# A change to a kernel

A Trainium2 kernel in raw Bass. Each change is traced through the code before it is run; then its result is given, and at the end why.

## The inputs

The reference program's inputs, by name, type and shape:

~~~text
L0_attn_x: float32 [32, 256, 128]
L0_attn_W_in: float32 [128, 512]
L0_attn_b_in: float32 [512]
L0_attn_conv_w: float32 [256, 1, 4]
L0_attn_conv_b: float32 [256]
L0_attn_W_xp: float32 [256, 32]
L0_attn_b_xp: float32 [32]
L0_attn_W_dt: float32 [256, 256]
L0_attn_b_dt: float32 [256]
L0_attn_A_log: float32 [256, 16]
L0_attn_D_skip: float32 [256]
L0_attn_W_out: float32 [256, 128]
L0_attn_b_out: float32 [128]
L0_attn_alpha: float32 [128]
L0_attn_beta: float32 [128]
L0_ffn_Wg: float32 [128, 8]
L0_ffn_W1: float32 [8, 128, 176]
L0_ffn_W2: float32 [8, 128, 176]
L0_ffn_W3: float32 [8, 176, 128]
L0_ffn_Ws1: float32 [128, 352]
L0_ffn_Ws2: float32 [128, 352]
L0_ffn_Ws3: float32 [352, 128]
~~~

## The kernel

This version passes the check below. Parts that the changes do not touch are left out, as marked.

~~~python
import math
from contextlib import ExitStack
import numpy as np
import concourse.bass as bass
from concourse import mybir
def macaron_kernel(nc, x, W_in, b_in, conv_w, conv_b, W_xp, b_xp, W_dt, b_dt, A_log, D_skip, W_out, b_out,
                   alpha, beta, Wg, W1, W2, W3, Ws1, Ws2, Ws3, out):
    F32, BF16, U32 = mybir.dt.float32, mybir.dt.bfloat16, mybir.dt.uint32
    ALU, ACT = mybir.AluOpType, mybir.ActivationFunctionType
    BATCH, LEN, C = x.shape
    E, _, H = W1.shape
    HS = Ws1.shape[1]
    DI = W_in.shape[1] // 2
    NS = A_log.shape[1]
    TAPS = conv_w.shape[2]
    P = 128
    NSEQ = 2
    TG = NSEQ * LEN
    TILES = TG // P
    G = BATCH // NSEQ
    HALVES = DI // P
    EH = E * H
    NCHUNK = -(-(EH + HS) // P)
    ECHUNK = EH // P
    LAST = EH + HS - (NCHUNK - 1) * P
    SLOTS = 2 * NS
    DI_TG = HALVES * TG
    PAD = TAPS - 1
    LN_EPS, STD_EPS = 1e-5, 1e-6
    PARTS = 3
    KP = 32 * PARTS
    ORDER = list(range(ECHUNK, NCHUNK)) + list(range(ECHUNK))
    def rows(j):
        return LAST if j == NCHUNK - 1 else P
    PLAN = {
        1: ["gate_y"], 2: ["outproj"], 3: ["x1n", "outT"], 4: ["resid"], 5: ["stats3"], 6: ["stats0"],
        7: ["ln_norm"], 8: ["norm0"], 11: ["stats1"], 12: ["norm1"], 13: ["xT1"], 14: ["xT0", "logits1"],
        15: ["route1"], 16: ["yT0", "addy0"], 17: ["stats2", "weights1"], 18: ["norm2", "wT1", "logits0"],
        19: ["route0", "xT2"], 20: ["in0"], 21: ["in1", "conv0a"], 22: ["in2", "conv0b", "conv1a"],
        23: ["in3", "conv1b"], 24: ["dt0", "weights0"], 25: ["dt1"], 26: ["xproj", "bcparts"],
        28: ["delta", "bcT"], 29: ["wT0"], 31: ["yT1", "addy1"],
    }
    UP0, UP1 = 0, 15
    DECAYS = {0: 2, 4: 4, 8: 6, 12: 8, 16: 10, 20: 12, 22: 14}
    MISC_ENTRY = ["xT0", "logits0", "wT0"]
    MISC_LEAD = ["yT0", "xT2", "in0", "in1", "in2", "in3", "dt0", "dt1", "xproj", "bcT"]
    MISC_TAIL = ["outproj", "outT", "xT1", "logits1", "wT1", "yT1"]
    def enters(k):
        return not isinstance(k, int) or 0 <= k + 2 < G
    def lead(k):
        return not isinstance(k, int) or 0 <= k + 1 < G
    def scans(k):
        return not isinstance(k, int) or 0 <= k < G
    def tail(k):
        return not isinstance(k, int) or k >= 1
    def misc_list(k):
        names = (enters(k) * MISC_ENTRY) + (lead(k) * MISC_LEAD) + (tail(k) * MISC_TAIL)
        return [n for s in range(SLOTS) for n in PLAN.get(s, []) if n in names]
    def before(k, names_of):
        if isinstance(k, int):
            return sum(len(names_of(i)) for i in range(-2, k))
        return sum(len(names_of(i)) for i in range(-2, 1)) + (k - 1) * len(names_of(1))
    def turn(k, name):
        return before(k, misc_list) + misc_list(k).index(name) + 1
    def turn_last(k, name):
        after = misc_list(k - 1 if isinstance(k, int) else 0)
        return before(k, misc_list) - (len(after) - 1 - after.index(name))
    def ffn_no(k, f):
        if isinstance(k, int) and k < 1:
            return k + 1
        if isinstance(k, int) and k >= G - 1:
            return 2 * (G - 1) + (k - (G - 1))
        return 2 * k + f
    def route_no(k, step):
        return ffn_no(k, 1) if step.endswith("1") else ffn_no(k + 1, 0)
    def fcount(k, f, per, n):
        return ffn_no(k, f) * per + n
    def f_parity(k, f):
        return ffn_no(k, f) % 2 if isinstance(k, int) else f
    def up_unit(k, slot):
        if UP0 <= slot < UP0 + NCHUNK and lead(k):
            return 0, slot - UP0
        if UP1 <= slot < UP1 + NCHUNK and tail(k):
            return 1, slot - UP1
        return None
    def gate_unit(k, slot):
        return up_unit(k, slot - 1) if slot else None
    def back_unit(k, slot):
        return up_unit(k, slot - 2) if slot > 1 else None
    def iterations(engine, body):
        body(-2, 0)
        body(-1, 1)
        body(0, 0)
        with engine.Fori(1, G - 3, 2) as k:
            body(k, 1)
            body(k + 1, 0)
        for k in range(G - 3, G + 1):
            body(k, k % 2)
    ctx = ExitStack()
    with ctx:
        def sb(name, shape, dt=F32):
            return ctx.enter_context(nc.sbuf_tensor(name, shape, dt))
        def pb(name, shape=(P, TG)):
            return ctx.enter_context(nc.psum_tensor(name, list(shape), F32))
        def sem(name):
            return ctx.enter_context(nc.semaphore(name))
        XS = 4
# ... lines 108 to 123 left out
        a_neg = sb("a_neg", [P, HALVES, NS])
        b_xp_b = sb("b_xp_b", [P, 2 * NS])
        alpha_b = sb("alpha_b", [P, C])
        beta_b = sb("beta_b", [P, C])
        ident = sb("ident", [P, P])
        ident_bf = sb("ident_bf", [P, P], BF16)
        sel_bc = sb("sel_bc", [KP, 2 * NS, P], BF16)
        sel_w = sb("sel_w", [KP, ECHUNK, P], BF16)
        pow_mhalf = sb("pow_mhalf", [P, TILES])
        pow_half = sb("pow_half", [P, TILES])
        pow_mone = sb("pow_mone", [P, TILES])
        ln_eps = sb("ln_eps", [P, TILES])
        std_eps = sb("std_eps", [P, TILES])
# ... lines 137 to 169 left out
        NSILU = 4
# ... lines 171 to 177 left out
        zs = [sb(f"zs{i}", [P, HALVES, TG]) for i in range(2)]
        dpre = sb("dpre", [P, HALVES, TG])
        dtmp = sb("dtmp", [P, HALVES, TG])
        delta = [sb(f"delta{i}", [P, HALVES, TG]) for i in range(2)]
        du = [sb(f"du{i}", [P, HALVES, TG]) for i in range(2)]
        bc = sb("bc", [P, TILES, 2 * NS])
        bcrem = sb("bcrem", [P, TILES, 2 * NS])
        bcrem2 = sb("bcrem2", [P, TILES, 2 * NS])
        bcparts = sb("bcparts", [P, TILES, KP], BF16)
        bcT = [sb(f"bcT{i}", [KP, TG], BF16) for i in range(2)]
        NA, NC = 4, 4
        decay = sb("decay", [P, NA, HALVES, NSEQ, LEN])
        dbx = sb("dbx", [P, 2, HALVES, TG])
        hist = sb("hist", [P, 2, HALVES, TG])
        crow = sb("crow", [P, NC, TG])
        prod = sb("prod", [P, 2, HALVES, TG])
        yacc = [sb(f"yacc{i}", [P, HALVES, TG]) for i in range(2)]
        yg = sb("yg", [P, HALVES, TG])
        oT = sb("oT", [P, TG])
        rtok = sb("rtok", [P, TILES, C])
        ps_h1 = [pb("ps_h1a"), pb("ps_h1b")]
        ps_h2 = [pb("ps_h2a"), pb("ps_h2b")]
        ps_wb, ps_y, ps_bc, ps_m = (pb(n) for n in ("ps_wb", "ps_y", "ps_bc", "ps_m"))
        consts_loaded = sem("consts_loaded")
        consts_made = sem("consts_made")
        a_exped = sem("a_exped")
        a_ready = sem("a_ready")
        pads_zero = sem("pads_zero")
        x_loaded = sem("x_loaded")
        x_stored = sem("x_stored")
        misc_full = sem("misc_full")
        misc_taken = sem("misc_taken")
# ... lines 210 to 217 left out
        wparts_ready = sem("wparts_ready")
        h1_full, h2_full, wb_full = sem("h1_full"), sem("h2_full"), sem("wb_full")
        silu_done, mid_done, gate_done, down_done = sem("silu_done"), sem("mid_done"), sem("gate_done"), sem("down_done")
        y_taken = sem("y_taken")
        xin_ready, conv_ready, xconv_ready = sem("xin_ready"), sem("conv_ready"), sem("xconv_ready")
        zs_ready, logterm_ready, softplus_chain = sem("zs_ready"), sem("logterm_ready"), sem("softplus_chain")
        delta_ready, du_ready, bcparts_ready = sem("delta_ready"), sem("du_ready"), sem("bcparts_ready")
        decay_ready, b_full, c_full, crow_ready = sem("decay_ready"), sem("b_full"), sem("c_full"), sem("crow_ready")
        dbx_done, scan_done, prod_done, acc_done = sem("dbx_done"), sem("scan_done"), sem("prod_done"), sem("acc_done")
        yg_ready = sem("yg_ready")
        ln_ready, ln_scaled, ln_shifted = sem("ln_ready"), sem("ln_scaled"), sem("ln_shifted")
        mamba_added = sem("mamba_added")
        dve_stats, dve_route, dve_conv, dve_bc, dve_fin = (sem(n) for n in (
            "dve_stats", "dve_route", "dve_conv", "dve_bc", "dve_fin"))
        class Chain:
            def __init__(self, engine, sem, per, number):
                self.engine, self.sem, self.per, self.at, self.n = engine, sem, per, number * per, 0
            def link(self, ins):
                self.n += 1
                ins.then_inc(self.sem, 1)
                self.engine.wait_ge(self.sem, self.at + self.n)
            def end(self):
                assert self.n == self.per, (self.n, self.per)
        N_CONSTS, N_MADE = 22, 23
        ROUTE_LINKS, FIN_LINKS = 12, 1
        NORM_LINKS = (3, 3, 3, 5)
        block = ctx.enter_context(nc.Block())
        @block.sync
        def _(sp):
            def load(g, slot):
                sp.dma_start(xres[:, slot, :, :],
                             x[bass.ds(g * NSEQ, NSEQ)].rearrange("b (t p) c -> p (b t) c", p=P)).then_inc(x_loaded, 16)
            def store(g, slot, k):
                sp.wait_ge(misc_taken, turn(k, "yT1"))
                sp.wait_ge(x_loaded, 16 * min(g + XS, G) if isinstance(k, int) else 16 * (g + XS))
                sp.dma_start(out[bass.ds(g * NSEQ, NSEQ)].rearrange("b (t p) c -> p (b t) c", p=P),
                             xres[:, slot, :, :]).then_inc(x_stored, 16)
                sp.wait_ge(x_stored, 16 * (g + 1))
            for g in range(XS):
                load(g, g)
                sp.wait_ge(x_loaded, 16 * (g + 1))
            with sp.Fori(1, G - XS + 1) as k:
                store(k - 1, (k - 1) % XS, k)
                load(k - 1 + XS, (k - 1) % XS)
            for k in range(G - XS + 1, G + 1):
                store(k - 1, (k - 1) % XS, k)
        @block.gpsimd
        def _(pool):
            made = 0
            def made_one(ins):
                nonlocal made
                made += 1
                ins.then_inc(consts_made, 1)
                pool.wait_ge(consts_made, made)
            made_one(nc.gpsimd.memset(ident[:], 0.0))
            made_one(nc.gpsimd.memset(ident_bf[:], 0.0))
            made_one(nc.gpsimd.memset(sel_bc[:], 0.0))
            made_one(nc.gpsimd.memset(sel_w[:], 1.0))
            made_one(nc.gpsimd.memset(pow_mhalf[:], -0.5))
            made_one(nc.gpsimd.memset(pow_half[:], 0.5))
            made_one(nc.gpsimd.memset(pow_mone[:], -1.0))
            made_one(nc.gpsimd.memset(ln_eps[:], LN_EPS))
            made_one(nc.gpsimd.memset(std_eps[:], STD_EPS))
            made_one(nc.gpsimd.memset(unbias[:], C / (C - 1)))
            made_one(nc.gpsimd.memset(euler[:], math.e))
            made_one(nc.gpsimd.iota(lanes[:], [[0, TILES * 2], [1, E]], base=0, channel_multiplier=0,
                                    allow_small_or_imprecise_dtypes=True))
            for m in (ident, ident_bf):
                made_one(nc.gpsimd.affine_select(out=m[:], in_=m[:], compare_op=ALU.not_equal, fill=1.0, base=0,
                                                 pattern=[[-1, P]], channel_multiplier=1))
            for q in range(PARTS):
                part = sel_bc[32 * q:32 * q + 32, :, :]
                made_one(nc.gpsimd.affine_select(out=part, in_=part, compare_op=ALU.not_equal, fill=1.0, base=0,
                                                 pattern=[[-1, 2 * NS], [0, P]], channel_multiplier=1))
                part = sel_w[32 * q:32 * q + 32, :, :]
                made_one(nc.gpsimd.affine_select(out=part, in_=part, compare_op=ALU.is_ge, fill=0.0, base=0,
                                                 pattern=[[P, ECHUNK], [1, P]], channel_multiplier=-H))
            for q in range(PARTS):
                part = sel_w[32 * q:32 * q + 32, :, :]
                made_one(nc.gpsimd.affine_select(out=part, in_=part, compare_op=ALU.is_ge, fill=0.0, base=H - 1,
                                                 pattern=[[-P, ECHUNK], [-1, P]], channel_multiplier=H))
            NORMS = {"stats0": 0, "stats1": 1, "stats2": 2, "stats3": 3}
            def norms_list(k):
                there = {"stats0": enters(k), "stats1": tail(k), "stats2": lead(k), "stats3": tail(k)}
                return [n for s in range(SLOTS) for n in PLAN.get(s, []) if there.get(n)
                        for _ in range(NORM_LINKS[NORMS[n]])]
            def norm_at(k, step):
                return before(k, norms_list) + norms_list(k).index(step)
# ... lines 306 to 325 left out
            def body(k, odd):
                nxt = 1 - odd
                behind = (k - 1) % XS if tail(k) else 0
                for slot in range(SLOTS):
                    for step in PLAN.get(slot, []):
                        if step == "stats0" and enters(k):
                            scale_and_bias(k, step, mv[0], ln_eps, rstd[0][:], nbias[0][:], k + 3)
                        elif step == "stats1" and tail(k):
                            scale_and_bias(k, step, mv[1], ln_eps, rstd[1][:], nbias[1][:], k)
                        elif step == "stats2" and lead(k):
                            scale_and_bias(k, step, mv1[:, nxt, :, :], ln_eps, rstd1[:, nxt, :],
                                           nbias1[:, nxt, :], k + 2)
                        elif step == "stats3" and tail(k):
                            scale_and_bias(k, step, mvr, unbias, stdr[:, 2, :], nbiasr[:], k)
                        elif (step == "route0" and enters(k)) or (step == "route1" and tail(k)):
                            n = route_no(k, step) + 1
                            pool.wait_ge(top_ready, n)
                            nc.gpsimd.tensor_tensor(drop[:], top[:, :, 1], top[:, :, 0], ALU.subtract
                                                    ).then_inc(drop_ready, 1)
                            pool.wait_ge(drop_ready, n)
                            nc.gpsimd.tensor_tensor(edrop[:], euler[:], drop[:], ALU.pow).then_inc(edrop_ready, 1)
                        elif step == "ln_norm" and tail(k):
                            pool.wait_ge(ln_ready, k)
                            nc.gpsimd.tensor_tensor(rtok[:], rtok[:], alpha_b[:].unsqueeze(1).to_broadcast(
                                [P, TILES, C]), ALU.mult).then_inc(ln_scaled, 1)
                            pool.wait_ge(ln_scaled, k)
                            nc.gpsimd.tensor_tensor(rtok[:], rtok[:], beta_b[:].unsqueeze(1).to_broadcast(
                                [P, TILES, C]), ALU.add).then_inc(ln_shifted, 1)
                            pool.wait_ge(ln_shifted, k)
                            nc.gpsimd.tensor_tensor(xres[:, behind, :, :], xres[:, behind, :, :], rtok[:], ALU.add
                                                    ).then_inc(mamba_added, 1)
                    if scans(k) and slot % 2 == 0:
                        s = slot // 2
                        c_all = crow[:, s % NC, :].unsqueeze(1).to_broadcast([P, HALVES, TG])
                        pool.wait_ge(scan_done, NS * k + s + 1)
                        pool.wait_ge(crow_ready, NS * k + s + 1)
                        if s == 0:
                            nc.gpsimd.tensor_tensor(yacc[odd][:], hist[:, s % 2, :, :], c_all, ALU.mult
                                                    ).then_inc(prod_done, 1)
                        else:
                            if s > 2 or not isinstance(k, int) or k > 0:
                                pool.wait_ge(acc_done, (NS - 1) * k + s - 2 + (s == 1))
                            nc.gpsimd.tensor_tensor(prod[:, s % 2, :, :], hist[:, s % 2, :, :], c_all, ALU.mult
                                                    ).then_inc(prod_done, 1)
                        if s > 1:
                            accumulate(k, odd, s - 1)
                        if s == NS - 1:
                            accumulate(k, odd, s)
            def accumulate(k, odd, s):
                pool.wait_ge(prod_done, NS * k + s + 1)
                if s > 1:
                    pool.wait_ge(acc_done, (NS - 1) * k + s - 1)
                nc.gpsimd.tensor_tensor(yacc[odd][:], yacc[odd][:], prod[:, s % 2, :, :], ALU.add
                                        ).then_inc(acc_done, 1)
            iterations(pool, body)
        @block.scalar
        def _(act):
            n_const = 0
            def const(dst, src):
                nonlocal n_const
                n_const += 1
                act.dma_start(dst, src).then_inc(consts_loaded, 16)
# ... lines 388 to 415 left out
            def take(k, name):
                act.wait_ge(misc_full, turn(k, name))
            def plain_wait():
                act.wait_ge(pads_zero, 5)
            def normalise(dst, src, bias, inv):
                for t in range(TILES):
                    ins = nc.scalar.activation(dst[:, t, :], src[:, t, :], ACT.Identity, bias=bias[:, t:t + 1],
                                               scale=inv[:, t:t + 1])
                return ins
            def decays(g, par, states):
                for s in states:
                    if s >= NA or not isinstance(g, int) or g > 0:
                        act.wait_ge(scan_done, NS * g + s - NA + 1)
                    if s == 0:
                        act.wait_ge(delta_ready, g + 1)
                    for half in range(HALVES):
                        d = delta[par][:, half, :].rearrange("p (b t) -> p b t", b=NSEQ)
                        ins = nc.scalar.activation(decay[:, s % NA, half, :, 1:LEN], d[:, :, 1:LEN], ACT.Exp,
                                                   scale=a_neg[:, half, s:s + 1])
                    ins.then_inc(decay_ready, 1)
            def copy_c(g, s):
                act.wait_ge(c_full, NS * g + s + 1)
                if s >= NC or not isinstance(g, int) or g > 0:
                    act.wait_ge(prod_done, NS * g + s - NC + 1)
                nc.scalar.activation(crow[:, s % NC, :], ps_bc[:], ACT.Copy).then_inc(crow_ready, 1)
            def body(k, odd):
                nxt = 1 - odd
                entering, ahead, behind = (k + 2) % XS, (k + 1) % XS, (k - 1) % XS if tail(k) else 0
                for slot in range(SLOTS):
                    if slot == SLOTS - 2 and lead(k):
                        copy_c(k + 1, 0)
                    elif slot % 2 == 0 and scans(k) and slot < SLOTS - 2:
                        copy_c(k, slot // 2 + 1)
                    if "dt1" in PLAN.get(slot - 1, []) and lead(k):
                        act.wait_ge(softplus_chain, (HALVES + 1) * (k + 2))
                        nc.scalar.activation(dtmp[:], dtmp[:], ACT.Ln, bias=1.0).then_inc(logterm_ready, 1)
                    u = up_unit(k, slot)
                    if u is not None:
                        f, pos = u
                        r = rows(ORDER[pos])
                        n = fcount(k, f, NCHUNK, pos)
                        act.wait_ge(h1_full, n + 1)
                        if not isinstance(n, int) or n >= NSILU:
                            act.wait_ge(gate_done, n - NSILU + 1)
                        place = (pos + NCHUNK * f_parity(k, f)) % NSILU
                        nc.scalar.activation(silu[0:r, place, :], ps_h1[pos % 2][0:r, :],
                                             ACT.Silu).then_inc(silu_done, 1)
                    for step in PLAN.get(slot, []):
# ... lines 464 to 479 left out
                        elif step == "x1n" and tail(k):
                            plain_wait()
                            act.wait_ge(nbias_ready[2], k)
                            if not isinstance(k, int) or k > 1:
                                act.wait_ge(mamba_added, k - 1)
                            normalise(rtok, xres[:, behind, :, :], nbias1[:, nxt, :], rstd1[:, nxt, :]
                                      ).then_inc(x1n_ready, 1)
                        elif step == "ln_norm" and tail(k):
                            act.wait_ge(nbias_ready[3], k)
                            normalise(rtok, rtok, nbiasr, stdr[:, 2, :]).then_inc(ln_ready, 1)
                        elif step == "wT0" and enters(k) or step == "wT1" and tail(k):
                            take(k, step)
                            nc.scalar.activation(wT[int(step[2])][:], ps_m[0:KP, 0:TG // 2].bitcast(BF16),
                                                 ACT.Copy).then_inc(misc_taken, 1)
                        elif step == "bcT" and lead(k):
                            take(k, step)
                            nc.scalar.activation(bcT[nxt][:], ps_m[0:KP, 0:TG // 2].bitcast(BF16),
                                                 ACT.Copy).then_inc(misc_taken, 1)
                        elif step == "yT0" and lead(k) or step == "yT1" and tail(k):
                            f = int(step[2])
                            act.wait_ge(down_done, fcount(k, f, NCHUNK, NCHUNK))
                            nc.scalar.activation(yT[f][:], ps_y[:], ACT.Copy).then_inc(y_taken, 1)
                        elif step == "outproj" and tail(k):
                            take(k, step)
                            nc.scalar.activation(oT[:], ps_m[:], ACT.Identity,
                                                 bias=b_out_c[:, 0:1]).then_inc(misc_taken, 1)
                        elif step in ("in0", "in1") and lead(k):
                            half = int(step[2])
                            take(k, step)
                            nc.scalar.activation(xin[:, half, :, PAD:PAD + LEN],
                                                 ps_m[:].rearrange("p (b t) -> p b t", b=NSEQ), ACT.Identity,
                                                 bias=b_in_c[:, half:half + 1]).then_inc(misc_taken, 1)
                        elif step in ("in2", "in3") and lead(k):
                            half = int(step[2]) - HALVES
# ... lines 514 to 523 left out
                        elif step in ("dt0", "dt1") and lead(k):
# ... lines 525 to 528 left out
                            nc.scalar.activation(dpre[:, half, :], ps_m[:], ACT.Identity,
                                                 bias=b_dt_c[:, half:half + 1]).then_inc(misc_taken, 1)
                            if half == HALVES - 1:
                                act.wait_ge(softplus_chain, (HALVES + 1) * (k + 2) - 1)
                                nc.scalar.activation(dtmp[:], dtmp[:], ACT.Exp, scale=-1.0
                                                     ).then_inc(softplus_chain, 1)
# ... lines 535 to 538 left out
            iterations(act, body)
        @block.vector
        def _(dve):
            nc.vector.memset(xin[:, :, :, 0:PAD], 0.0).then_inc(pads_zero, 1)
            nc.vector.memset(decay[:, :, :, :, 0:1], 0.0).then_inc(pads_zero, 1)
            nc.vector.memset(wparts[:], 0.0).then_inc(pads_zero, 1)
            nc.vector.memset(bcparts[:], 0.0).then_inc(pads_zero, 1)
            dve.wait_ge(a_exped, 1)
            nc.vector.tensor_scalar(a_neg[:], a_exp[:], -1.0, None, ALU.mult).then_inc(a_ready, 1)
            nc.vector.memset(mid[:], 0.0).then_inc(pads_zero, 1)
            dve.wait_ge(consts_loaded, 16 * N_CONSTS)
            dve.wait_ge(consts_made, N_MADE)
            dve.wait_ge(pads_zero, 5)
            def plain_wait():
                dve.wait_ge(pads_zero, 5)
            def statistics(src, which, agg, number):
                chain = Chain(dve, dve_stats, 1, number)
                for t in range(TILES):
                    ins = nc.vector.bn_stats(bnst[:, which, t, :], src[:, t, :])
                chain.link(ins)
                chain.end()
                nc.vector.memset(carrier[:], 0.0)
                for t in range(TILES):
                    ins = nc.vector.bn_aggr(agg[:, t, :], bnst[:, which, t, :])
                ins.then_inc(mv_ready[which], 1)
            STATS = {"stats0": 0, "stats1": 1, "stats2": 2, "stats3": 3}
            def stats_list(k):
                there = {"stats0": enters(k), "stats1": tail(k), "stats2": lead(k), "stats3": tail(k)}
                return [STATS[n] for s in range(SLOTS) for n in PLAN.get(s, []) if there.get(n)]
            def stats_no(k, which):
                return before(k, stats_list) + stats_list(k).index(which)
            def split(chain, whole, rem, rem2, parts, width):
                hi, md, lo = (parts[:, :, 32 * q:32 * q + width] for q in range(PARTS))
                chain.link(nc.vector.tensor_copy(hi, whole))
                chain.link(nc.vector.tensor_tensor(rem, whole, hi, ALU.subtract))
                chain.link(nc.vector.tensor_copy(md, rem))
                chain.link(nc.vector.tensor_tensor(rem2, rem, md, ALU.subtract))
                return nc.vector.tensor_copy(lo, rem2)
            route_chain = conv_chain = conv_last = None
            def input_term(g, par, s):
                dve.wait_ge(b_full, NS * g + s + 1)
                if s == 0:
                    dve.wait_ge(du_ready, g + 1)
                nc.vector.tensor_tensor(dbx[:, s % 2, :, :], du[par][:],
                                        ps_bc[:].unsqueeze(1).to_broadcast([P, HALVES, TG]), ALU.mult
                                        ).then_inc(dbx_done, 1)
            def body(k, odd):
# ... lines 586 to 588 left out
                for slot in range(SLOTS):
# ... lines 590 to 628 left out
                    for step in PLAN.get(slot, []):
# ... lines 630 to 704 left out
                        elif step == "delta" and lead(k):
                            dve.wait_ge(logterm_ready, k + 2)
                            nc.vector.scalar_tensor_tensor(delta[nxt][:], dpre[:], 0.0, dtmp[:], ALU.max, ALU.add
                                                           ).then_inc(delta_ready, 1)
                            dve.wait_ge(delta_ready, k + 2)
                            nc.vector.tensor_tensor(du[nxt][:], delta[nxt][:], xconv[nxt][:], ALU.mult
                                                    ).then_inc(du_ready, 1)
                        elif step == "bcparts" and lead(k):
                            dve.wait_ge(misc_full, turn(k, "xproj"))
                            nc.vector.tensor_tensor(
                                bc[:], ps_m[:, 0:TILES * 2 * NS].rearrange("p (t n) -> p t n", t=TILES),
                                b_xp_b[:].unsqueeze(1).to_broadcast([P, TILES, 2 * NS]), ALU.add
                            ).then_inc(misc_taken, 1)
                            dve.wait_ge(misc_taken, turn(k, "xproj"))
                            chain = Chain(dve, dve_bc, 4, k + 1)
                            split(chain, bc[:], bcrem[:], bcrem2[:], bcparts, 2 * NS).then_inc(bcparts_ready, 1)
                            chain.end()
                        elif step == "gate_y" and tail(k):
                            dve.wait_ge(acc_done, (NS - 1) * k)
                            chain = Chain(dve, dve_fin, FIN_LINKS, k - 1)
                            for half in range(HALVES):
                                ins = nc.vector.scalar_tensor_tensor(yg[:, half, :], xconv[nxt][:, half, :],
                                                                     d_c[:, half:half + 1], yacc[nxt][:, half, :],
                                                                     ALU.mult, ALU.add)
                            chain.link(ins)
                            nc.vector.tensor_tensor(yg[:], yg[:], zs[nxt][:], ALU.mult).then_inc(yg_ready, 1)
                            chain.end()
                        elif step == "resid" and tail(k):
                            dve.wait_ge(x1n_ready, k)
                            dve.wait_ge(misc_full, turn(k, "outT"))
                            r2 = rtok[:].rearrange("p t c -> p (t c)")
                            nc.vector.tensor_tensor(r2, r2, ps_m[:], ALU.add).then_inc(misc_taken, 1)
                        elif step == "stats3" and tail(k):
                            plain_wait()
                            dve.wait_ge(misc_taken, turn(k, "outT"))
                            statistics(rtok, 3, mvr, stats_no(k, 3))
            iterations(dve, body)
        @block.tensor
        def _(pe):
            pe.wait_ge(consts_loaded, 16 * N_CONSTS)
            pe.wait_ge(consts_made, N_MADE)
            def claim(k, name):
                n = turn(k, name) - 1
                if not isinstance(n, int) or n > 0:
                    pe.wait_ge(misc_taken, n)
            def to_rows(src, width, idn, dst):
                for t in range(TILES):
                    ins = nc.tensor.transpose(dst[0:width, t * P:(t + 1) * P], src[:, t, :] if len(src.shape) == 3
                                              else src[:, t * P:(t + 1) * P], idn[:])
                return ins
            def row_c(g, par, s):
                if s or not isinstance(g, int) or g > 0:
                    pe.wait_ge(dbx_done, NS * g + s)
                nc.tensor.matmul(ps_bc[:], sel_bc[:, NS + s, :], bcT[par][:], start=True, stop=True
                                 ).then_inc(c_full, 1)
            def row_b(g, par, s):
                pe.wait_ge(crow_ready, NS * g + s + 1)
                nc.tensor.matmul(ps_bc[:], sel_bc[:, s, :], bcT[par][:], start=True, stop=True).then_inc(b_full, 1)
            def body(k, odd):
                nxt = 1 - odd
                for slot in range(SLOTS):
                    if slot == SLOTS - 2 and lead(k):
                        pe.wait_ge(misc_taken, turn(k, "bcT"))
                        row_c(k + 1, nxt, 0)
                    elif slot == SLOTS - 1 and lead(k):
                        row_b(k + 1, nxt, 0)
                    elif scans(k) and slot < SLOTS - 2:
                        (row_b if slot % 2 else row_c)(k, odd, slot // 2 + 1)
                    g = gate_unit(k, slot)
                    if g is not None and ORDER[g[1]] < ECHUNK:
                        f, pos = g
                        if ORDER[pos] == 0:
                            pe.wait_ge(misc_taken, turn(k, "wT1") if f else turn_last(k, "wT0"))
                        pe.wait_ge(gate_done, fcount(k, f, NCHUNK, pos))
                        nc.tensor.matmul(ps_wb[:], sel_w[:, ORDER[pos], :], wT[f][:], start=True, stop=True
                                         ).then_inc(wb_full, 1)
                    u = up_unit(k, slot)
                    if u is not None:
# ... lines 783 to 786 left out
                        if pos == 0:
                            pe.wait_ge(misc_taken, turn(k, "xT1") if f else turn_last(k, "xT0"))
                        if not isinstance(n, int) or n >= 2:
                            pe.wait_ge(silu_done, n - 1)
# ... lines 791 to 807 left out
                    for step in PLAN.get(slot, []):
                        if step == "xT0" and enters(k) or step == "xT1" and tail(k) or step == "xT2" and lead(k):
                            f = int(step[2])
                            pe.wait_ge(norm_ready[f], (k + 3, k, k + 2)[f])
                            claim(k, step)
                            to_rows(xn[f], P, ident, ps_m).then_inc(misc_full, 1)
                        elif step == "logits0" and enters(k) or step == "logits1" and tail(k):
                            f = int(step[6])
                            claim(k, step)
                            for t in range(TILES):
                                ins = nc.tensor.matmul(ps_m[:, t * E:(t + 1) * E], xnT[f][:, t * P:(t + 1) * P],
                                                       wg[:], start=True, stop=True)
                            ins.then_inc(misc_full, 1)
                        elif step == "wT0" and enters(k) or step == "wT1" and tail(k):
                            pe.wait_ge(wparts_ready, route_no(k, step) + 1)
                            claim(k, step)
                            to_rows(wparts, KP, ident_bf, ps_m[:, 0:TG // 2].bitcast(BF16)).then_inc(misc_full, 1)
                        elif step == "bcT" and lead(k):
                            pe.wait_ge(bcparts_ready, k + 2)
                            claim(k, step)
                            to_rows(bcparts, KP, ident_bf, ps_m[:, 0:TG // 2].bitcast(BF16)).then_inc(misc_full, 1)
                        elif step == "yT0" and lead(k) or step == "yT1" and tail(k):
                            f = int(step[2])
                            pe.wait_ge(y_taken, ffn_no(k, f) + 1)
                            claim(k, step)
                            to_rows(yT[f], P, ident, ps_m).then_inc(misc_full, 1)
                        elif step in ("in0", "in1", "in2", "in3") and lead(k):
                            c = int(step[2])
                            claim(k, step)
                            nc.tensor.matmul(ps_m[:], w_in[:, c * P:(c + 1) * P], xnT[2][:], start=True, stop=True
                                             ).then_inc(misc_full, 1)
                        elif step in ("dt0", "dt1") and lead(k):
                            c = int(step[2])
                            pe.wait_ge(xconv_ready, HALVES * (k + 2))
                            claim(k, step)
                            for half in range(HALVES):
# ... lines 844 to 867 left out
_INS = ["x", "W_in", "b_in", "conv_w", "conv_b", "W_xp", "b_xp", "W_dt", "b_dt", "A_log", "D_skip", "W_out", "b_out",
        "alpha", "beta"]
_FFN = ["Wg", "W1", "W2", "W3", "Ws1", "Ws2", "Ws3"]
def kernel(**inputs):
# ... lines 872 to 875 left out
    for name in [f"L0_attn_{n}" for n in _INS] + [f"L0_ffn_{n}" for n in _FFN]:
        a = np.ascontiguousarray(inputs[name])
        arrays[name] = a
        args.append(nc.dram_tensor(name, a.shape, mybir.dt.from_np(a.dtype), kind="ExternalInput").ap())
    shape = arrays["L0_attn_x"].shape
    out = nc.dram_tensor("out", shape, mybir.dt.float32, kind="ExternalOutput").ap()
# ... lines 882 to 885 left out
~~~

## The check

Each version is built for the chip and then run in the instruction-level simulator with its race detector on. The run must end, and the outputs must be finite and agree with the reference within bounds. A version can fail by a data race, a semaphore race, a deadlock, NaN or inf, wrong values, a read of memory that it has not written, or a refusal by the build. The simulator fills memory that was never written with NaN and refuses most reads of bytes that still belong to an earlier tile.

## Change 1, to the kernel above

~~~diff
--- before.py
+++ after.py
@@ -37,13 +37,13 @@
         7: ["ln_norm"], 8: ["norm0"], 11: ["stats1"], 12: ["norm1"], 13: ["xT1"], 14: ["xT0", "logits1"],
         15: ["route1"], 16: ["yT0", "addy0"], 17: ["stats2", "weights1"], 18: ["norm2", "wT1", "logits0"],
         19: ["route0", "xT2"], 20: ["in0"], 21: ["in1", "conv0a"], 22: ["in2", "conv0b", "conv1a"],
-        23: ["in3", "conv1b"], 24: ["dt0", "weights0"], 25: ["dt1"], 26: ["xproj", "bcparts"],
-        28: ["delta", "bcT"], 29: ["wT0"], 31: ["yT1", "addy1"],
+        23: ["in3", "conv1b"], 24: ["dt0", "weights0"], 25: ["dt1"], 26: ["xproj", "bparts"],
+        27: ["cT"], 28: ["delta", "bT"], 29: ["wT0"], 31: ["yT1", "addy1"],
     }
     UP0, UP1 = 0, 15
     DECAYS = {0: 2, 4: 4, 8: 6, 12: 8, 16: 10, 20: 12, 22: 14}
     MISC_ENTRY = ["xT0", "logits0", "wT0"]
-    MISC_LEAD = ["yT0", "xT2", "in0", "in1", "in2", "in3", "dt0", "dt1", "xproj", "bcT"]
+    MISC_LEAD = ["yT0", "xT2", "in0", "in1", "in2", "in3", "dt0", "dt1", "xproj", "cT", "bT"]
     MISC_TAIL = ["outproj", "outT", "xT1", "logits1", "wT1", "yT1"]
     def enters(k):
         return not isinstance(k, int) or 0 <= k + 2 < G
@@ -127,7 +127,7 @@
         beta_b = sb("beta_b", [P, C])
         ident = sb("ident", [P, P])
         ident_bf = sb("ident_bf", [P, P], BF16)
-        sel_bc = sb("sel_bc", [KP, 2 * NS, P], BF16)
+        sel_b = sb("sel_b", [KP, NS, P], BF16)
         sel_w = sb("sel_w", [KP, ECHUNK, P], BF16)
         pow_mhalf = sb("pow_mhalf", [P, TILES])
         pow_half = sb("pow_half", [P, TILES])
@@ -181,10 +181,11 @@
         delta = [sb(f"delta{i}", [P, HALVES, TG]) for i in range(2)]
         du = [sb(f"du{i}", [P, HALVES, TG]) for i in range(2)]
         bc = sb("bc", [P, TILES, 2 * NS])
-        bcrem = sb("bcrem", [P, TILES, 2 * NS])
-        bcrem2 = sb("bcrem2", [P, TILES, 2 * NS])
-        bcparts = sb("bcparts", [P, TILES, KP], BF16)
-        bcT = [sb(f"bcT{i}", [KP, TG], BF16) for i in range(2)]
+        brem = sb("brem", [P, TILES, NS])
+        brem2 = sb("brem2", [P, TILES, NS])
+        bparts = sb("bparts", [P, TILES, KP], BF16)
+        bT = [sb(f"bT{i}", [KP, TG], BF16) for i in range(2)]
+        cT = sb("cT", [NS, TG])
         NA, NC = 4, 4
         decay = sb("decay", [P, NA, HALVES, NSEQ, LEN])
         dbx = sb("dbx", [P, 2, HALVES, TG])
@@ -195,6 +196,7 @@
         yg = sb("yg", [P, HALVES, TG])
         oT = sb("oT", [P, TG])
         rtok = sb("rtok", [P, TILES, C])
+        c_rows = nc.dram_tensor("c_rows", [2, NS, TG], F32)
         ps_h1 = [pb("ps_h1a"), pb("ps_h1b")]
         ps_h2 = [pb("ps_h2a"), pb("ps_h2b")]
         ps_wb, ps_y, ps_bc, ps_m = (pb(n) for n in ("ps_wb", "ps_y", "ps_bc", "ps_m"))
@@ -221,8 +223,10 @@
         y_taken = sem("y_taken")
         xin_ready, conv_ready, xconv_ready = sem("xin_ready"), sem("conv_ready"), sem("xconv_ready")
         zs_ready, logterm_ready, softplus_chain = sem("zs_ready"), sem("logterm_ready"), sem("softplus_chain")
-        delta_ready, du_ready, bcparts_ready = sem("delta_ready"), sem("du_ready"), sem("bcparts_ready")
-        decay_ready, b_full, c_full, crow_ready = sem("decay_ready"), sem("b_full"), sem("c_full"), sem("crow_ready")
+        delta_ready, du_ready, bparts_ready = sem("delta_ready"), sem("du_ready"), sem("bparts_ready")
+        decay_ready, b_full = sem("decay_ready"), sem("b_full")
+        crow_ready = [sem(f"crow_ready{i}") for i in range(2)]
+        c_stored = sem("c_stored")
         dbx_done, scan_done, prod_done, acc_done = sem("dbx_done"), sem("scan_done"), sem("prod_done"), sem("acc_done")
         yg_ready = sem("yg_ready")
         ln_ready, ln_scaled, ln_shifted = sem("ln_ready"), sem("ln_scaled"), sem("ln_shifted")
@@ -253,14 +257,35 @@
                 sp.dma_start(out[bass.ds(g * NSEQ, NSEQ)].rearrange("b (t p) c -> p (b t) c", p=P),
                              xres[:, slot, :, :]).then_inc(x_stored, 16)
                 sp.wait_ge(x_stored, 16 * (g + 1))
+            def rows_c(g, par, p):
+                if p > 1 or not isinstance(g, int) or g > 0:
+                    sp.wait_ge(prod_done, NS * g + 2 * p - 2)
+                if p == 0:
+                    sp.wait_ge(misc_taken, turn(g - 1, "cT"))
+                    sp.dma_start(c_rows[par, :, :], cT[:]).then_inc(c_stored, 16)
+                    sp.wait_ge(c_stored, 16 * (g + 1))
+                sp.dma_start(crow[:, (p % 2) * 2:(p % 2) * 2 + 2, :],
+                             c_rows[par, 2 * p:2 * p + 2, :].partition_broadcast(P)).then_inc(crow_ready[p % 2], 16)
+            def body(k, odd):
+                if scans(k):
+                    for p in range(1, NS // 2):
+                        rows_c(k, odd, p)
+                if lead(k):
+                    rows_c(k + 1, 1 - odd, 0)
+                if tail(k):
+                    store(k - 1, (k - 1) % XS, k)
+                    if not isinstance(k, int) or k - 1 + XS < G:
+                        load(k - 1 + XS, (k - 1) % XS)
             for g in range(XS):
                 load(g, g)
                 sp.wait_ge(x_loaded, 16 * (g + 1))
-            with sp.Fori(1, G - XS + 1) as k:
-                store(k - 1, (k - 1) % XS, k)
-                load(k - 1 + XS, (k - 1) % XS)
-            for k in range(G - XS + 1, G + 1):
-                store(k - 1, (k - 1) % XS, k)
+            body(-1, 1)
+            body(0, 0)
+            with sp.Fori(1, G - XS - 1, 2) as k:
+                body(k, 1)
+                body(k + 1, 0)
+            for k in range(G - XS - 1, G + 1):
+                body(k, k % 2)
         @block.gpsimd
         def _(pool):
             made = 0
@@ -271,7 +296,7 @@
                 pool.wait_ge(consts_made, made)
             made_one(nc.gpsimd.memset(ident[:], 0.0))
             made_one(nc.gpsimd.memset(ident_bf[:], 0.0))
-            made_one(nc.gpsimd.memset(sel_bc[:], 0.0))
+            made_one(nc.gpsimd.memset(sel_b[:], 0.0))
             made_one(nc.gpsimd.memset(sel_w[:], 1.0))
             made_one(nc.gpsimd.memset(pow_mhalf[:], -0.5))
             made_one(nc.gpsimd.memset(pow_half[:], 0.5))
@@ -286,9 +311,9 @@
                 made_one(nc.gpsimd.affine_select(out=m[:], in_=m[:], compare_op=ALU.not_equal, fill=1.0, base=0,
                                                  pattern=[[-1, P]], channel_multiplier=1))
             for q in range(PARTS):
-                part = sel_bc[32 * q:32 * q + 32, :, :]
+                part = sel_b[32 * q:32 * q + 32, :, :]
                 made_one(nc.gpsimd.affine_select(out=part, in_=part, compare_op=ALU.not_equal, fill=1.0, base=0,
-                                                 pattern=[[-1, 2 * NS], [0, P]], channel_multiplier=1))
+                                                 pattern=[[-1, NS], [0, P]], channel_multiplier=1))
                 part = sel_w[32 * q:32 * q + 32, :, :]
                 made_one(nc.gpsimd.affine_select(out=part, in_=part, compare_op=ALU.is_ge, fill=0.0, base=0,
                                                  pattern=[[P, ECHUNK], [1, P]], channel_multiplier=-H))
@@ -358,7 +383,8 @@
                         s = slot // 2
                         c_all = crow[:, s % NC, :].unsqueeze(1).to_broadcast([P, HALVES, TG])
                         pool.wait_ge(scan_done, NS * k + s + 1)
-                        pool.wait_ge(crow_ready, NS * k + s + 1)
+                        if s % 2 == 0:
+                            pool.wait_ge(crow_ready[s // 2 % 2], 16 * (NS // 4 * k + s // 4 + 1))
                         if s == 0:
                             nc.gpsimd.tensor_tensor(yacc[odd][:], hist[:, s % 2, :, :], c_all, ALU.mult
                                                     ).then_inc(prod_done, 1)
@@ -433,19 +459,10 @@
                         ins = nc.scalar.activation(decay[:, s % NA, half, :, 1:LEN], d[:, :, 1:LEN], ACT.Exp,
                                                    scale=a_neg[:, half, s:s + 1])
                     ins.then_inc(decay_ready, 1)
-            def copy_c(g, s):
-                act.wait_ge(c_full, NS * g + s + 1)
-                if s >= NC or not isinstance(g, int) or g > 0:
-                    act.wait_ge(prod_done, NS * g + s - NC + 1)
-                nc.scalar.activation(crow[:, s % NC, :], ps_bc[:], ACT.Copy).then_inc(crow_ready, 1)
             def body(k, odd):
                 nxt = 1 - odd
                 entering, ahead, behind = (k + 2) % XS, (k + 1) % XS, (k - 1) % XS if tail(k) else 0
                 for slot in range(SLOTS):
-                    if slot == SLOTS - 2 and lead(k):
-                        copy_c(k + 1, 0)
-                    elif slot % 2 == 0 and scans(k) and slot < SLOTS - 2:
-                        copy_c(k, slot // 2 + 1)
                     if "dt1" in PLAN.get(slot - 1, []) and lead(k):
                         act.wait_ge(softplus_chain, (HALVES + 1) * (k + 2))
                         nc.scalar.activation(dtmp[:], dtmp[:], ACT.Ln, bias=1.0).then_inc(logterm_ready, 1)
@@ -491,9 +508,12 @@
                             take(k, step)
                             nc.scalar.activation(wT[int(step[2])][:], ps_m[0:KP, 0:TG // 2].bitcast(BF16),
                                                  ACT.Copy).then_inc(misc_taken, 1)
-                        elif step == "bcT" and lead(k):
+                        elif step == "cT" and lead(k):
                             take(k, step)
-                            nc.scalar.activation(bcT[nxt][:], ps_m[0:KP, 0:TG // 2].bitcast(BF16),
+                            nc.scalar.activation(cT[:], ps_m[0:NS, :], ACT.Copy).then_inc(misc_taken, 1)
+                        elif step == "bT" and lead(k):
+                            take(k, step)
+                            nc.scalar.activation(bT[nxt][:], ps_m[0:KP, 0:TG // 2].bitcast(BF16),
                                                  ACT.Copy).then_inc(misc_taken, 1)
                         elif step == "yT0" and lead(k) or step == "yT1" and tail(k):
                             f = int(step[2])
@@ -542,7 +562,7 @@
             nc.vector.memset(xin[:, :, :, 0:PAD], 0.0).then_inc(pads_zero, 1)
             nc.vector.memset(decay[:, :, :, :, 0:1], 0.0).then_inc(pads_zero, 1)
             nc.vector.memset(wparts[:], 0.0).then_inc(pads_zero, 1)
-            nc.vector.memset(bcparts[:], 0.0).then_inc(pads_zero, 1)
+            nc.vector.memset(bparts[:], 0.0).then_inc(pads_zero, 1)
             dve.wait_ge(a_exped, 1)
             nc.vector.tensor_scalar(a_neg[:], a_exp[:], -1.0, None, ALU.mult).then_inc(a_ready, 1)
             nc.vector.memset(mid[:], 0.0).then_inc(pads_zero, 1)
@@ -709,7 +729,7 @@
                             dve.wait_ge(delta_ready, k + 2)
                             nc.vector.tensor_tensor(du[nxt][:], delta[nxt][:], xconv[nxt][:], ALU.mult
                                                     ).then_inc(du_ready, 1)
-                        elif step == "bcparts" and lead(k):
+                        elif step == "bparts" and lead(k):
                             dve.wait_ge(misc_full, turn(k, "xproj"))
                             nc.vector.tensor_tensor(
                                 bc[:], ps_m[:, 0:TILES * 2 * NS].rearrange("p (t n) -> p t n", t=TILES),
@@ -717,7 +737,7 @@
                             ).then_inc(misc_taken, 1)
                             dve.wait_ge(misc_taken, turn(k, "xproj"))
                             chain = Chain(dve, dve_bc, 4, k + 1)
-                            split(chain, bc[:], bcrem[:], bcrem2[:], bcparts, 2 * NS).then_inc(bcparts_ready, 1)
+                            split(chain, bc[:, :, 0:NS], brem[:], brem2[:], bparts, NS).then_inc(bparts_ready, 1)
                             chain.end()
                         elif step == "gate_y" and tail(k):
                             dve.wait_ge(acc_done, (NS - 1) * k)
@@ -752,24 +772,18 @@
                     ins = nc.tensor.transpose(dst[0:width, t * P:(t + 1) * P], src[:, t, :] if len(src.shape) == 3
                                               else src[:, t * P:(t + 1) * P], idn[:])
                 return ins
-            def row_c(g, par, s):
+            def row_b(g, par, s):
                 if s or not isinstance(g, int) or g > 0:
                     pe.wait_ge(dbx_done, NS * g + s)
-                nc.tensor.matmul(ps_bc[:], sel_bc[:, NS + s, :], bcT[par][:], start=True, stop=True
-                                 ).then_inc(c_full, 1)
-            def row_b(g, par, s):
-                pe.wait_ge(crow_ready, NS * g + s + 1)
-                nc.tensor.matmul(ps_bc[:], sel_bc[:, s, :], bcT[par][:], start=True, stop=True).then_inc(b_full, 1)
+                nc.tensor.matmul(ps_bc[:], sel_b[:, s, :], bT[par][:], start=True, stop=True).then_inc(b_full, 1)
             def body(k, odd):
                 nxt = 1 - odd
                 for slot in range(SLOTS):
                     if slot == SLOTS - 2 and lead(k):
-                        pe.wait_ge(misc_taken, turn(k, "bcT"))
-                        row_c(k + 1, nxt, 0)
-                    elif slot == SLOTS - 1 and lead(k):
+                        pe.wait_ge(misc_taken, turn(k, "bT"))
                         row_b(k + 1, nxt, 0)
-                    elif scans(k) and slot < SLOTS - 2:
-                        (row_b if slot % 2 else row_c)(k, odd, slot // 2 + 1)
+                    elif scans(k) and slot < SLOTS - 2 and slot % 2 == 0:
+                        row_b(k, odd, slot // 2 + 1)
                     g = gate_unit(k, slot)
                     if g is not None and ORDER[g[1]] < ECHUNK:
                         f, pos = g
@@ -822,10 +836,13 @@
                             pe.wait_ge(wparts_ready, route_no(k, step) + 1)
                             claim(k, step)
                             to_rows(wparts, KP, ident_bf, ps_m[:, 0:TG // 2].bitcast(BF16)).then_inc(misc_full, 1)
-                        elif step == "bcT" and lead(k):
-                            pe.wait_ge(bcparts_ready, k + 2)
-                            claim(k, step)
-                            to_rows(bcparts, KP, ident_bf, ps_m[:, 0:TG // 2].bitcast(BF16)).then_inc(misc_full, 1)
+                        elif step == "cT" and lead(k):
+                            pe.wait_ge(bparts_ready, k + 2)
+                            claim(k, step)
+                            to_rows(bc[:, :, NS:2 * NS], NS, ident, ps_m).then_inc(misc_full, 1)
+                        elif step == "bT" and lead(k):
+                            claim(k, step)
+                            to_rows(bparts, KP, ident_bf, ps_m[:, 0:TG // 2].bitcast(BF16)).then_inc(misc_full, 1)
                         elif step == "yT0" and lead(k) or step == "yT1" and tail(k):
                             f = int(step[2])
                             pe.wait_ge(y_taken, ffn_no(k, f) + 1)
~~~

### Trace

1. The diff, in order.
   - PLAN and MISC_LEAD: `bcparts` becomes `bparts`, `cT` enters at slot 27, and `bcT` becomes `bT` at slot 28.
   - SBUF: `sel_bc`→`sel_b` [KP,NS,P], `bcrem`/`bcrem2`→`brem`/`brem2`, `bcparts`→`bparts`, `bcT`→`bT`, plus new `cT` [NS,TG].
   - DRAM: new `c_rows` [2,NS,TG].
   - Semaphores: `c_full` goes, `crow_ready` becomes a pair, `c_stored` is new.
   - SP: `rows_c`, and a `body` with a new loop split.
   - Pool: memset and select of `sel_b`; the `crow_ready` wait on even `s`.
   - ACT: `copy_c` removed; copies of `cT` and `bT`.
   - DVE: the split takes the B half of `bc`.
   - PE: `row_c` removed, `row_b` on even slots, transposes for `cT` and `bT`.

2. Sizes. SLOTS = 2*NS, and PLAN reaches slot 31, so NS = 16. With TG at most 512 (one PSUM bank), `sel_b` saves 4096 B per partition, the remainders save space, and `cT` adds at most 2048 B. SBUF use falls. One more semaphore than before.

3. Constants. Made on Pool: 12 memsets/iota, 2 identities, 6 selects in the first loop and 3 in the second, 23 = N_MADE. `pads_zero` still gets five. In each 32-row part of `sel_b`, row p is 1 only for s = p, p < 16. Rows 16 to 31 are 0, and the `bT` rows they meet come from zeroed `bparts` columns, not NaN. Rebuilding hi+md+lo of B works as before.

4. Is the ps_m turn order kept? The list is now ..., xproj (26), cT (27), bT (28), wT0 (29). PE emits `cT` in slot 27 after `bparts_ready >= k+2` and `claim`, which asks for the xproj turn. That turn's `misc_taken` comes from the DVE add that writes all of `bc`, so `bc[:, :, NS:2*NS]` is written. `bT` claims the cT turn, and its `bparts_ready` wait stands earlier on the same queue. Each turn has one taker, for `cT` and `bT` on ACT. `turn_last` counts from the end of the same list, so it follows. Counts agree.

5. Is the C transpose legal? The source `bc[:, t, 16:32]` is fp32 [128,16], the identity is fp32 [128,128], the output is fp32 `ps_m[0:16, t*P:(t+1)*P]`. This is the form `xT0` uses, with fewer columns. ACT reads `ps_m[0:NS,:]` and writes fp32 `cT`. C needs no bf16 parts now, because DMA moves it untouched.

6. Reuse of `bc` and `bparts`: the next DVE write waits `misc_full` for the next xproj, which PE issues after this body's transposes in program order; matmuls complete in program order by the Trainium skill's TensorE page. Closed.

7. `crow` counts. For p = 0..7, the semaphore is p%2, four DMAs each per group. Pool at s=0 waits sem 0 for 16*(4k+1); s=2 waits sem 1 for 16*(4k+1); s=4 waits sem 0 for 16*(4k+2); s=14 waits sem 1 for 16*(4k+4). DMA p=2 is the second of sem 0, p=7 the fourth of sem 1. Odd s uses the same pair as its predecessor on the same queue.

8. Could two DMAs be in flight on one of those semaphores, or overwrite a pair still in use? p=2 waits `prod_done` 16g+2: products 0 and 1 are done, so p=0 had landed. p=7 waits 16g+12: products 10 and 11, pair p=5, are done. p=1 with g>0 waits 16g, which covers s=14,15 of g-1 (p=7). p=0 with g>0 waits 16g-2, which covers s=12,13 (p=6). For g=0, p=0 and p=1 are first uses of different halves and different semaphores. The Trainium skill's DMA page warns that a semaphore shared by two DMAs in flight can pass early; here each has one.

9. DRAM scratch. The store to `c_rows[par]` follows `misc_taken` at turn(g-1,"cT"), the increment of ACT's write of `cT`. The broadcast reads follow `c_stored >= 16*(g+1)`, so read after write is held by a full completion. Rewriting `c_rows[par]` at g+2 comes after prod_done 16(g+2)-2, and all reads of group g were consumed long before.

10. Does ACT rewrite `cT` in body k while the store of group k still reads it? Pool's s=0 in body k waits `crow_ready`, whose DMA SP issued after `c_stored`. Pool then does stats3 in slot 5, and ACT's `ln_norm` in slot 7 waits `nbias_ready[3], k`, before slot 27. For k=0 no tail exists; the route is Pool's stats2 in slot 17 and norm2 on ACT, or the scan waits, partly in omitted lines. For k=-1 nothing earlier exists.

11. Removed waits. ACT lost `c_full` and `prod_done`; these guarded `ps_bc` and `crow`, which ACT no longer touches. PE lost `crow_ready`, which guarded `ps_bc` against the C copy. Now `ps_bc` only holds B rows: `row_b(g,s)` waits `dbx_done` 16g+s. Slot 0 issues s=1, slot 28 s=15, slot 30 next group's s=0 after the bT turn. Those `dbx_done` waits are the ones `row_c` had in the same slots. Did the old route protect `hist`? It ordered only products at least four states back, too weak for two buffers, so DVE's guard must be another, in omitted lines. `bT[nxt]` is overwritten after `take`, behind all older `row_b` matmuls on PE.

12. SP loops. Bodies -1 and 0, then Fori(1, G-5, 2), then G-5..G. The other engines' Fori(1,G-3,2) with pairs needs even G, so G-5 is odd and parities agree. For G=8: k=1,2 in the loop, then 3..8, with loads for k=1..4 (groups 4..7). Inside the loop, k is at most G-6, so the unconditional load names at most group G-3. G is BATCH // NSEQ, 32 // 2 = 16 here. Loads issued before store(k) number k-1+4, matching 16*(g+XS).

13. Deadlock? SP body k waits prod_done up to 16k+12, then cT of body k, then yT1's turn of body k, and then issues p=1 of k+1. Pool's first need for that is body k+1 slot 4. Finishing body k needs only p≤7 of k, already issued. PE slot 27 waits DVE slot 26, which needs B rows issued no later than before. No cycle; only a delay at the group's start.

14. Operands: `partition_broadcast(P)` of [2,TG] gives [128,2,TG], matching the `crow` half; the source may repeat. fp32 to fp32 needs no cast, so the SP queue is legal. The store has matching [16,TG] sides.

15. Weighing. No fault found. The riskiest new access is the reuse of `crow` halves by DMA, closed by `sp.wait_ge(prod_done, NS * g + 2 * p - 2)`; next is `cT` reuse, closed through Pool's `crow_ready` wait and `nbias_ready[3]`. The small remaining doubt is the hidden DVE guards. The forecast is a pass.

Verdict before the run: it passes the check (chance of passing: 85 in 100).

### Result

The version passed the check. It also gave the right result on a Trainium2 chip.

## Why change 1 passed

A near version failed with a data race:

~~~text
RaceCondition: Single-core race (core 0)
WRITE(crow) without proper synchronization with prior op READ(crow) which is Pool instruction #753, but this WRITE is only synchronized with Pool instructions through #751. The current op is SDMA packets on HWDGE queue of SP (qSPDynamicHW) engines 0,1,2,3,4,5,6,7,8,9,10,11,12,13,14,15 (#147 on engine 0).
Prior Instruction I-1055 :  PL TensorTensor wait:S[acc_done]>=R[Pool_tmp_1052] out=[dt.float32@prod_set:[[2048, 128], [1, 1024]]] in=[dt.float32@hist_set:[[2048, 128], [1, 1024]], dt.float32@crow_set+1024:[[2048, 128], [0, 2], [1, 512]]] op=AluOpType.mult  update:S[prod_done]++1
[cut]
~~~

From that version to this one:

~~~diff
--- before.py
+++ after.py
@@ -243,5 +243,4 @@
             def end(self):
                 assert self.n == self.per, (self.n, self.per)
-        LOOP_END = G - XS - (G - XS + 1) % 2 + 1
         N_CONSTS, N_MADE = 22, 23
         ROUTE_LINKS, FIN_LINKS = 12, 1
@@ -283,8 +282,8 @@
             body(-1, 1)
             body(0, 0)
-            with sp.Fori(1, LOOP_END, 2) as k:
+            with sp.Fori(1, G - XS - 1, 2) as k:
                 body(k, 1)
                 body(k + 1, 0)
-            for k in range(LOOP_END, G + 1):
+            for k in range(G - XS - 1, G + 1):
                 body(k, k % 2)
         @block.gpsimd
~~~

The handover of `crow` halves to DMA could break most easily. `sp.wait_ge(prod_done, NS * g + 2 * p - 2)` guards it only if SP runs each body once, in order. For even G, `Fori(1, G - XS - 1, 2)` runs bodies 1 to G-6, and `range(G - XS - 1, G + 1)` starts at G-5.

In the near version, even G gives `LOOP_END` = G-4. The loop's last k is G-5, so it already runs body G-4, and the tail then runs body G-4 again. Its p=1 wait asks for 16(G-4) products, a count already passed. The strongest earlier `prod_done` wait, p=0 of the next group, asked for 16(G-4)+14, which covers s=0 to 13. The repeated p=1 DMA writes `crow` slots 2 and 3, while s=14 reads slot 2.

The message fits: `crow_set+1024` is slot 2 at 512 elements per slot, and the output is `prod_set` at parity 0. Pool order is product 13, accumulate 12, product 14, matching #751 and #753. The group number is not in the message, so that pairing is likely. In the right split, p=1 of the next group waits for all 16 products.

The deciding rule comes from the code: a cumulative wait guards a rewrite only when each body is issued once.

The trace in hindsight. The forecast was right. Steps 7, 8 and 12 decided it: the counts per half, and the loop split that makes them valid. Step 12's split, hand-run for G=8 (1, 2, then 3..8), is exactly where the near version differs.

Step 13 is false in one number: "SP body k waits prod_done up to 16k+12, then cT". The p=0 call first waits for 16(k+1)-2 = 16k+14. That needs s=13, whose pair p=6 is already issued, so no cycle follows.

Steps 10 and 11 rested partly on left-out lines (`nbias_ready[3]`, norm2, the guard of `hist`). The pass settles those orders for the tested shapes.

To carry over. When an engine's work moves into a new runtime loop with a static head and tail, list the body numbers run at the seams for the actual parity of the trip count. A body run twice meets cumulative semaphore waits that have already passed, so they no longer guard its writes.
